# A change to a kernel

A Trainium2 kernel in raw Bass. Each change is traced through the code before it is run; then its result is given, and at the end why.

## The inputs

From the reference program:

~~~python
kernel_name = 'mk_adaln_ffn_d1_seqx_r8_42eab4'
~~~

The reference program's inputs, by name, type and shape:

~~~text
x: float32 [64, 32, 512]
cond_128: float32 [64, 128]
L0_cond_W0: float32 [128, 128]
L0_cond_b0: float32 [128]
L0_cond_W1: float32 [128, 128]
L0_cond_b1: float32 [128]
L0_cond_W2: float32 [128, 8]
L0_cond_b2: float32 [8]
L0_cond_weight: float32 [8, 32, 32, 1]
L0_cond_bias_k: float32 [8, 32]
L0_ffn_gate_w: float32 [512, 8]
L0_ffn_up_w: float32 [512, 1024]
L0_ffn_down_w: float32 [1024, 512]
L0_ffn_fc1_w: float32 [512, 256]
L0_ffn_fc2_w: float32 [256, 512]
L0_ffn_expert_w: float32 [256, 256]
L0_ffn_ln_gamma: float32 [512]
L0_ffn_ln_beta: float32 [512]
~~~

## The kernel

This version passes the check below. Parts that the changes do not touch are left out, as marked.

~~~python
import concourse.bass as bass
from concourse import mybir
from contextlib import ExitStack
def adaln_ffn_kernel(
    nc: bass.Bass,
    x: bass.AP,
    mlp: bass.AP,
    kernels: bass.AP,
    latents: bass.AP,
    experts: bass.AP,
    up_w: bass.AP,
    down_w: bass.AP,
    affine: bass.AP,
    out: bass.AP,
):
    fp32 = mybir.dt.float32
    f32r = mybir.dt.float32r
    ALU = mybir.AluOpType
    ACT = mybir.ActivationFunctionType
    AX = mybir.AxisListType
    NB, C, HID = x.shape
    D = mlp.shape[0]
    K = mlp.shape[1] - NB - 2 * D - 2
    LO, K2 = slice(0, K), 2 * K
    ONE_BITS = 0x3F800000
    INT = up_w.shape[1]
    LAT = experts.shape[0]
    NE = latents.shape[1] - LAT
    P = 128
    G = P // C
    NT = NB // G
    TB = 4
    TOK = TB * P
    NBLK = NT // TB
    HC, IC, LC = HID // P, INT // P, LAT // P
    FIRST, REST = slice(0, LAT + HID // 2), slice(LAT + HID // 2, LAT + HID)
    EPS = 1e-5
    WB = 4
    UP_COLS = [(0, 1), (1, 1), (2, 2), (4, 2), (6, 2)]
    DNC = IC // 4
    UP_BANK = [m % WB for m in range(IC)]
    LAT_BANK = [0, 1]
    GATE_BANK = 2
    MIX_BANK = [3, 5, 7, 0]
# ... lines 45 to 52 left out
    aggb_dram = nc.dram_tensor("aggb_dram", (NB * C,), fp32).ap()
    ctx = ExitStack()
    with ctx:
        def sb(name, shape, dt=fp32):
            return ctx.enter_context(nc.sbuf_tensor(name, shape, dt))
        def sem(name):
            return ctx.enter_context(nc.semaphore(name))
# ... lines 60 to 81 left out
        out_buf = late[:, TB * HID:2 * TB * HID].rearrange("p (t n) -> p t n", t=TB)
        top8 = sb("top8", [P, TB, NE])
        top2 = sb("top2", [P, TB])
        stats = sb("stats", [P, 6])
        last_stats = sb("last_stats", [P, 2, 6])
        mv = sb("mv", [P, 2])
        rstd = sb("rstd", [P, 1])
        agg = sb("agg", [P, NT, C])
        mix = sb("mix", [P, TB, P])
        agg_b = sb("agg_b", [P, NB * C])
        affine_sb = sb("affine_sb", [P, 2, HID])
        gamma_b = affine_sb[:, 0, :]
        beta_b = affine_sb[:, 1, :]
        latents_sb = sb("latents_sb", [P, HC, LAT + NE])
        fc1_raw = latents_sb[:, :, 0:LAT]
        gate_raw = latents_sb[:, :, LAT:LAT + NE]
        experts_sb = sb("experts_sb", [P, LC, LAT + HID])
        expert_T = experts_sb[:, :, 0:LAT]
        fc2_raw = experts_sb[:, :, LAT:LAT + HID]
# ... lines 101 to 112 left out
        bias_sb = sb("bias_sb", [K2, C + K])
        bias_raw = bias_sb[:, 0:C]
        idle = sb("idle", [P, P], f32r)
        b2_rows = sb("b2_rows", [NB, K])
# ... lines 117 to 125 left out
        att = sb("att", [NB, 2, K])
        att_T = sb("att_T", [K2, NB])
        first_terms = relu_sq[:, :, :].rearrange("p a (t o k) -> p (a t) o k", o=C, k=K)
        next_terms = y_buf[:, :, :].rearrange("p a (t o k) -> p (a t) o k", o=C, k=K)
# ... lines 130 to 138 left out
        ident = sb("ident", [P, P])
# ... lines 140 to 144 left out
        ps = ctx.enter_context(nc.psum_tensor("ps", [P, 8, TOK], fp32))
        H1 = ps[:, 4, 0:2 * NB].rearrange("p (a b) -> p a b", a=2)
        H2 = ps[:, 4, 2 * NB:4 * NB].rearrange("p (a b) -> p a b", a=2)
        LOGIT = ps[0:NB, 2, 0:K]
        ATT_T = ps[0:K2, 4, 256:256 + NB]
        ATT_P = ps[:, 1, 0:NT * K].rearrange("p (t k) -> p t k", k=K)
        WEIGHT_T = ps[:, 5, 0:K * C]
        IDLE = ps[:, 0, 0:2 * P].rearrange("p (a n) -> p a n", a=2)
        GATE = ps[:, GATE_BANK, 0:P].rearrange("p (t r) -> p t r", t=TB)
        FIRST_BIAS = ps[:, 1, :]
        AGGB_ROWS = ps[0:NB, 0, 2 * P:2 * P + C]
        Q = [ps[:, 6, :], ps[:, 7, :]]
        SPREAD = ps[:, 3, 0:P]
        LAST = slice((TB - 1) * P, TB * P)
        lat_scaled = relu_sq[:, :, 0:P]
        def shared(t):
            return ps[:, 4 + t % 2, :]
        def routed(t):
            return ps[:, 6 + t % 2, :]
        def last_shared(half):
            return [shared(TB - 1), ps[:, LAT_BANK[0], :]][half][:, 0:HID // 2]
        mlp_loaded = [sem(f"mlp_loaded{i}") for i in range(2)]
        weight_loaded = sem("weight_loaded")
        bias_loaded = sem("bias_loaded")
# ... lines 169 to 178 left out
        const_ready = sem("const_ready")
# ... lines 180 to 189 left out
        attT_done = sem("attT_done")
        attT_copied = sem("attT_copied")
        sel_g_ready = sem("sel_g_ready")
        sel_ready = sem("sel_ready")
# ... lines 194 to 202 left out
        first_terms_ready = sem("first_terms_ready")
        first_agg_ready = sem("first_agg_ready")
        next_terms_ready = sem("next_terms_ready")
        next_agg_ready = sem("next_agg_ready")
        q_done = sem("q_done")
        q_hi_ready = sem("q_hi_ready")
        q_lo_ready = sem("q_lo_ready")
        attb_ready = sem("attb_ready")
        attb_hi_ready = [sem(f"attb_hi_ready{i}") for i in range(2)]
        attb_lo_ready = sem("attb_lo_ready")
        rows_done = sem("rows_done")
        rows_copied = sem("rows_copied")
        rows_stored = sem("rows_stored")
        aggb_loaded = sem("aggb_loaded")
        mix0_act = sem("mix0_act")
        mix0_dve = sem("mix0_dve")
        mix0_pool = sem("mix0_pool")
        up_hi_ready = sem("up_hi_ready")
        up_lo_ready = sem("up_lo_ready")
        fc1_hi_ready = sem("fc1_hi_ready")
        fc1_lo_ready = sem("fc1_lo_ready")
        down_hi_ready = sem("down_hi_ready")
        down_lo_ready = sem("down_lo_ready")
        mix_ready = sem("mix_ready")
        mix_done = sem("mix_done")
        h_ready = sem("h_ready")
        h_kept = sem("h_kept")
# ... lines 230 to 262 left out
        def wait_past(eng, semaphore, value):
            if not (isinstance(value, int) and value == 0):
                eng.wait_ge(semaphore, value)
        block = ctx.enter_context(nc.Block())
        @block.sync
        def _(sp):
# ... lines 269 to 290 left out
            def load_next_x(b):
                sp.wait_ge(mix_done, HC * (b + 1))
                sp.wait_ge(xbeta_ready, b + 1)
                sp.dma_start(x_cur[:, :, :], x_v[:, bass.ds((b + 1) * TB, TB), :]).then_inc(x_loaded, 16)
            def store_block(b, tiles=TB):
                for t in range(tiles):
                    sp.wait_ge(final_done, TB * b + t + 1)
                    sp.dma_start(out_v[:, bass.ds(b * TB + t, 1), :],
                                 out_buf[:, t:t + 1, :]).then_inc(stored[t], 16)
            with sp.Fori(0, NBLK - 1) as b:
# ... lines 301 to 303 left out
            for half in (0, 1):
                cols = slice(half * HID // 2, (half + 1) * HID // 2)
                sp.wait_ge(final_done, NT + half)
                sp.dma_start(out_v[:, NT - 1:NT, cols], out_buf[:, TB - 1:TB, cols]).then_inc(stored[TB - 1], 16)
            for t in range(TB - 1):
                sp.wait_ge(stored[t], 16 * NBLK)
            sp.wait_ge(stored[TB - 1], 16 * (NBLK + 1))
        @block.gpsimd
        def _(pool):
            nc.gpsimd.memset(ident[:, :], 0.0).then_inc(zeroed, 1)
            pool.wait_ge(zeroed, 1)
            nc.gpsimd.affine_select(out=ident[:, :], in_=ident[:, :], compare_op=ALU.not_equal, fill=1.0,
                                    base=0, pattern=[[-1, P]], channel_multiplier=1).then_inc(const_ready, 1)
            nc.gpsimd.memset(mix[:, :, :], 0.0).then_inc(const_ready, 1)
            nc.gpsimd.memset(half[:, :], -0.5).then_inc(const_ready, 1)
            nc.gpsimd.memset(bias_rows.bitcast(mybir.dt.uint32), 0).then_inc(const_ready, 1)
            pool.wait_ge(bias_loaded, 16)
            pool.wait_ge(attT_copied, 1)
            for part in (0, 1):
                cols = slice(part * TOK // 2, (part + 1) * TOK // 2)
                seqs = slice(part * TOK // C // 2, (part + 1) * TOK // C // 2)
                nc.gpsimd.tensor_tensor(
                    att_bias[:, cols].rearrange("k (b o) -> k b o", o=C),
                    att_T[:, seqs].unsqueeze(2).to_broadcast([K2, TOK // C // 2, C]),
                    bias_raw.unsqueeze(1).to_broadcast([K2, TOK // C // 2, C]),
                    ALU.mult).then_inc(attb_ready, 1)
            pool.wait_ge(const_ready, 4)
            pool.wait_ge(attb_ready, 2)
            pool.wait_ge(first_agg_ready, 1)
            r = slice((G - 1) * C, G * C)
            nc.gpsimd.tensor_copy(mix[r, 0:2, r], agg[r, 0:2, :]).then_inc(mix0_pool, 1)
            pool.wait_ge(mix0_pool, 1)
            for part in (0, 1):
                cols = slice(part * TOK // 2, (part + 1) * TOK // 2)
                pool.wait_ge(attb_hi_ready[part], 1)
                nc.gpsimd.tensor_tensor(bias_parts[LO, cols], att_bias[LO, cols], bias_parts[LO, cols].bitcast(fp32),
                                        ALU.subtract).then_inc(attb_lo_ready, 1)
            def next_mix(b):
                pool.wait_ge(mix_done, HC * (b + 1))
                pool.wait_ge(xbeta_ready, b + 1)
                pool.wait_ge(next_agg_ready, b + 1)
                for g in range(G):
                    if g > 0:
                        pool.wait_ge(mix_ready, G * b + g)
                    r = slice(g * C, (g + 1) * C)
                    nc.gpsimd.tensor_copy(mix[r, :, r], agg[r, bass.ds((b + 1) * TB, TB), :]).then_inc(mix_ready, 1)
            def x_plus_beta(b):
                pool.wait_ge(x_loaded, 16 * (b + 1))
                pool.wait_ge(final_done, TB * b)
                nc.gpsimd.tensor_tensor(x_beta, x_cur[:, :, :],
                                        beta_b.unsqueeze(1).to_broadcast([P, TB, HID]),
                                        ALU.add).then_inc(xbeta_ready, 1)
            def inverse_deviations(b):
                for t in range(TB):
                    pool.wait_ge(mv_done, 2 * (TB * b + t + 1))
                    nc.gpsimd.tensor_tensor(rstd[:, :], mv[:, 1:2], half[:, :], ALU.pow).then_inc(rstd_done, 1)
            pool.wait_ge(affine_loaded, 16)
            next_mix(0)
            pool.wait_ge(mix_ready, G)
            inverse_deviations(0)
            with pool.Fori(1, NBLK - 1) as b:
                x_plus_beta(b)
                next_mix(b)
                pool.wait_ge(mix_ready, G * (b + 1))
                inverse_deviations(b)
            x_plus_beta(NBLK - 1)
            inverse_deviations(NBLK - 1)
        @block.scalar
        def _(act):
            act.dma_start(weight_raw[:, :, :], weight_v).then_inc(weight_loaded, 16)
            act.dma_start(mlp_sb[:, NB + D:], mlp[:, NB + D:]).then_inc(mlp_loaded[1], 16)
            act.dma_start(bias_sb[:, :], kernels[0:K2, C * C:]).then_inc(bias_loaded, 16)
            act.wait_ge(dve_const, 2)
            nc.scalar.activation(warm[:, :], warm[:, :], ACT.Gelu).then_inc(warmed, 1)
# ... lines 378 to 388 left out
            act.wait_ge(inv_done, 1)
            nc.scalar.mul(att[:, :, :], att_exp[:, :].unsqueeze(1).to_broadcast([NB, 2, K]),
                          exp_inv[:, 0:1]).then_inc(att_done, 1)
            act.wait_ge(attT_done, 1)
            nc.scalar.copy(att_T[:, :], ATT_T).then_inc(attT_copied, 1)
            def split_up(i):
                m, n = UP_COLS[i]
                cols = slice(m * P, (m + n) * P)
                act.wait_ge(up_loaded[i], 16)
                nc.scalar.copy(up_hi[:, :, cols], up_raw[:, :, cols]).then_inc(up_hi_ready, n)
            def q_high(lc):
                act.wait_ge(q_done, lc + 1)
                nc.scalar.copy(q_hi[:, lc, :], Q[lc]).then_inc(q_hi_ready, 1)
            def mix_high(b):
                for c in range(HC):
                    act.wait_ge(h_ready, HC * (b - 1) + c + 1)
                    nc.scalar.copy(h_hi[:, c, :], h_sum[c]).then_inc(h_hi_ready, 1)
            def first_mix_high(c):
                act.wait_ge(h_kept, c + 1)
                nc.scalar.copy(h_hi[:, c, :], h_sum[c]).then_inc(h_hi_ready, 1)
            def bias_high(part):
                cols = slice(part * TOK // 2, (part + 1) * TOK // 2)
                act.wait_ge(attb_ready, part + 1)
                nc.scalar.copy(bias_parts[:, cols], att_bias[:, cols]).then_inc(attb_hi_ready[part], 1)
            def first_mix_tiles(pair):
                act.wait_ge(first_agg_ready, pair + 1)
                for g in ((0, 1, 2), (0, 1))[pair]:
                    r = slice(g * C, (g + 1) * C)
                    ts = slice(2 * pair, 2 * pair + 2)
                    nc.scalar.copy(mix[r, ts, r], agg[r, ts, :]).then_inc(mix0_act, 1)
            act.wait_ge(const_ready, 4)
            bias_high(0)
            first_mix_tiles(0)
            bias_high(1)
            first_mix_tiles(1)
            act.wait_ge(first_terms_ready, 2)
            nc.scalar.copy(att_P[:, :, :], ATT_P).then_inc(attP_copied, 1)
            split_up(0)
            act.wait_ge(bias_spread, 1)
            nc.scalar.copy(agg_b[:, 0:TOK], FIRST_BIAS).then_inc(bias_copied, 1)
            act.wait_ge(rows_done, 1)
            nc.scalar.copy(aggb_rows[:, :], AGGB_ROWS).then_inc(rows_copied, 1)
            split_up(1)
            for c in range(HC):
                first_mix_high(c)
            for i in range(2, len(UP_COLS)):
                split_up(i)
            act.wait_ge(latents_loaded, 16)
            nc.scalar.copy(fc1_hi[:, :, :], fc1_raw).then_inc(fc1_hi_ready, 1)
            def relu_square(b, m):
                act.wait_ge(up_done, IC * b + m + 1)
                wait_past(act, sq_lo_ready, IC * b + max(m - 1, 0))
                nc.scalar.activation(relu_sq[:, m % 2, :], ps[:, UP_BANK[m], :], ACT.Relu).then_inc(relu_done, 1)
                act.wait_ge(relu_done, IC * b + m + 1)
                nc.scalar.activation(relu_sq[:, m % 2, :], relu_sq[:, m % 2, :], ACT.Square).then_inc(square_done, 1)
            def latent_gate(b):
                for lc in range(LC):
                    act.wait_ge(lat_done, LC * b + lc + 1)
                    nc.scalar.copy(lat_hi[:, lc, :], ps[:, LAT_BANK[lc], :]).then_inc(lat_hi_ready, 1)
                act.wait_ge(gate_done, G * (b + 1))
                nc.scalar.copy(gate_rows[:, :, :], GATE).then_inc(gate_copied, 1)
            def scale_routed(b, tiles=TB):
                act.wait_ge(top2_done, b + 1)
                for t in range(tiles):
                    act.wait_ge(routed_done, TB * b + t + 1)
                    wait_past(act, final_done, TB * b + max(t - 1, 0))
                    nc.scalar.mul(y_buf[:, t % 2, :], routed(t), top2[:, t:t + 1]).then_inc(scaled_done, 1)
            def down_high(i):
                ks = slice(i * DNC, (i + 1) * DNC)
                act.wait_ge(down_loaded[i], 16)
                nc.scalar.copy(down_hi[:, ks, :], down_raw[:, ks, :]).then_inc(down_hi_ready, 1)
            for m in range(IC):
                relu_square(0, m)
# ... lines 462 to 481 left out
            act.wait_ge(spread_done, 1)
            nc.scalar.copy(spread_sb, SPREAD).then_inc(spread_copied, 1)
            for lc in range(LC):
                act.wait_ge(lat_scaled_ready, lc + 1)
                nc.scalar.copy(lat_hi[:, lc, LAST], lat_scaled[:, lc, :]).then_inc(last_hi_ready, 1)
            scale_routed(NBLK - 1, TB - 1)
        @block.vector
        def _(dve):
            nc.vector.memset(idle[:, :].bitcast(mybir.dt.uint32), ONE_BITS).then_inc(dve_const, 1)
            nc.vector.memset(warm[:, :], 0.0).then_inc(dve_const, 1)
            nc.vector.memset(weight_pad, 0.0).then_inc(padded, 1)
            nc.vector.memset(repeat[:, :, :], 0.0).then_inc(padded, 1)
            nc.vector.memset(ones[:, :].bitcast(mybir.dt.uint32), ONE_BITS).then_inc(dve_const, 1)
            dve.wait_ge(const_ready, 1)
            nc.vector.tensor_reduce(sel_g[:, :], ident[0:NB, 0:NB].rearrange("b (t g) -> b g t", g=G), AX.X,
                                    ALU.add).then_inc(sel_g_ready, 1)
            nc.vector.tensor_reduce(in_tile[:, :], ident[0:NB, 0:NB].rearrange("b (t g) -> b t g", g=G), AX.X,
                                    ALU.add).then_inc(sel_g_ready, 1)
            dve.wait_ge(sel_g_ready, 1)
            nc.vector.tensor_copy(sel[0:NB, :, :], sel_g[:, :].unsqueeze(2).to_broadcast([NB, G, C])).then_inc(sel_ready, 1)
            dve.wait_ge(padded, 2)
            nc.vector.tensor_copy(repeat[0:C, :, :], ident[0:C, 0:C].unsqueeze(1).to_broadcast([C, G, C])
                                  ).then_inc(repeat_ready, 1)
            nc.vector.memset(sel[NB:P, :, :], 0.0).then_inc(padded, 1)
            nc.vector.memset(att_tiles[NB:P, :, :], 0.0).then_inc(padded, 1)
            dve.wait_ge(weight_loaded, 16)
            nc.vector.transpose(weight_t[:, :, :].rearrange("i k o -> i (k o)"),
                                weight_raw[:, :, :].rearrange("o k i -> o (k i)")).then_inc(weight_t_ready, 1)
            dve.wait_ge(logit_done, 1)
            dve.wait_ge(b2_loaded, 16)
            nc.vector.tensor_tensor(logit_sb[:, :], LOGIT, b2_rows[:, :], ALU.add).then_inc(logit_ready, 1)
            dve.wait_ge(logit_ready, 1)
            nc.vector.tensor_reduce(neg_max[:, :], logit_sb[:, :], AX.X, ALU.max, negate=True).then_inc(max_done, 1)
            dve.wait_ge(exp_done, 1)
            nc.vector.reciprocal(exp_inv[:, :], exp_sum[:, :]).then_inc(inv_done, 1)
            dve.wait_ge(inv_done, 1)
            dve.wait_ge(sel_g_ready, 2)
            nc.vector.scalar_tensor_tensor(
                out=att_tiles[0:NB, :, :], in0=att_exp[:, :].unsqueeze(1).to_broadcast([NB, NT, K]),
                scalar=exp_inv[:, 0:1], in1=in_tile[:, :].unsqueeze(2).to_broadcast([NB, NT, K]),
                op0=ALU.mult, op1=ALU.mult).then_inc(att_tiles_ready, 1)
            dve.wait_ge(weightT_done, 1)
            nc.vector.tensor_copy(weight_T[:, :, :], WEIGHT_T.rearrange("p (k o) -> p o k", o=C)
                                  ).then_inc(weightT_copied, 1)
            dve.wait_ge(weightT_copied, 1)
            dve.wait_ge(attP_done, 1)
            for pair in (0, 1):
                ts = slice(2 * pair, 2 * pair + 2)
                nc.vector.tensor_tensor(
                    first_terms[:, ts, :, :], weight_T[:, :, :].unsqueeze(1).to_broadcast([P, 2, C, K]),
                    ATT_P[:, ts, :].unsqueeze(2).to_broadcast([P, 2, C, K]), ALU.mult).then_inc(first_terms_ready, 1)
                dve.wait_ge(first_terms_ready, pair + 1)
                nc.vector.tensor_reduce(agg[:, ts, :], first_terms[:, ts, :, :], AX.X, ALU.add
                                        ).then_inc(first_agg_ready, 1)
            def split_up(m, n=1):
                cols = slice(m * P, (m + n) * P)
                dve.wait_ge(up_hi_ready, m + n)
                nc.vector.tensor_tensor(up_lo[:, :, cols], up_raw[:, :, cols],
                                        up_hi[:, :, cols].bitcast(fp32), ALU.subtract).then_inc(up_lo_ready, n)
            def q_low(lc):
                dve.wait_ge(q_hi_ready, lc + 1)
                nc.vector.tensor_tensor(q_lo[:, lc, :], Q[lc], q_hi[:, lc, :].bitcast(fp32),
                                        ALU.subtract).then_inc(q_lo_ready, 1)
            def mix_bias(b, c):
                dve.wait_ge(mix_done, HC * b + c + 1)
                nc.vector.tensor_tensor(h_sum[c], ps[:, MIX_BANK[c], :],
                                        agg_b[:, bass.ds(b * TOK, TOK)], ALU.add).then_inc(h_ready, 1)
            def first_mix_bias(c):
                if c >= 2:
                    dve.wait_ge(q_done, LC)
                dve.wait_ge(mix_done, c + 1)
                nc.vector.tensor_tensor(h_sum[c], ps[:, MIX0_BANK[c], :], agg_b[:, 0:TOK], ALU.add).then_inc(h_kept, 1)
            def first_mix_low(c):
                dve.wait_ge(h_hi_ready, c + 1)
                nc.vector.tensor_tensor(h_lo[:, c, :], h_sum[c], h_hi[:, c, :].bitcast(fp32),
                                        ALU.subtract).then_inc(h_lo_ready, 1)
            def spread_aggregate(b):
                if isinstance(b, int) and b == 0:
                    dve.wait_ge(attP_copied, 1)
                    dve.wait_ge(mix0_act, 5)
                else:
                    dve.wait_ge(mix_ready, G * b)
                nc.vector.tensor_tensor(
                    next_terms, weight_T[:, :, :].unsqueeze(1).to_broadcast([P, TB, C, K]),
                    att_P[:, bass.ds((b + 1) * TB, TB), :].unsqueeze(2).to_broadcast([P, TB, C, K]),
                    ALU.mult).then_inc(next_terms_ready, 1)
            def sum_aggregate(b):
                dve.wait_ge(next_terms_ready, b + 1)
                nc.vector.tensor_reduce(agg[:, bass.ds((b + 1) * TB, TB), :], next_terms, AX.X, ALU.add).then_inc(next_agg_ready, 1)
            def mix_low(b, c):
                dve.wait_ge(h_hi_ready, HC * b + c + 1)
                nc.vector.tensor_tensor(h_lo[:, c, :], h_sum[c], h_hi[:, c, :].bitcast(fp32),
                                        ALU.subtract).then_inc(h_lo_ready, 1)
            dve.wait_ge(const_ready, 2)
            dve.wait_ge(first_agg_ready, 2)
            for g in (2, 3):
                r = slice(g * C, (g + 1) * C)
                nc.vector.tensor_copy(mix[r, 2:TB, r], agg[r, 2:TB, :]).then_inc(mix0_dve, 1)
            split_up(0)
            dve.wait_ge(bias_copied, 1)
            first_mix_bias(0)
            split_up(1)
            first_mix_bias(1)
            first_mix_low(0)
            first_mix_bias(2)
            first_mix_low(1)
            first_mix_bias(3)
            first_mix_low(2)
            first_mix_low(3)
            split_up(2, 2)
            split_up(4, 2)
            split_up(6, 2)
            def split_square(b, m):
                dve.wait_ge(square_done, IC * b + m + 1)
                nc.vector.tensor_copy(sq_hi[:, m, :], relu_sq[:, m % 2, :]).then_inc(sq_hi_ready, 1)
                dve.wait_ge(sq_hi_ready, IC * b + m + 1)
                nc.vector.tensor_tensor(sq_lo[:, m, :], relu_sq[:, m % 2, :], sq_hi[:, m, :].bitcast(fp32),
                                        ALU.subtract).then_inc(sq_lo_ready, 1)
            def latent_low(b):
                for lc in range(LC):
                    dve.wait_ge(lat_hi_ready, LC * b + lc + 1)
                    nc.vector.tensor_tensor(lat_lo[:, lc, :], ps[:, LAT_BANK[lc], :],
                                            lat_hi[:, lc, :].bitcast(fp32), ALU.subtract).then_inc(lat_lo_ready, 1)
            def top_two(b):
                dve.wait_ge(gate_copied, b + 1)
                nc.vector.transpose(logits[:, :, :].rearrange("p t e -> p (t e)"),
                                    gate_rows[:, :, :].rearrange("p t r -> p (t r)")).then_inc(gate_turned, 1)
                dve.wait_ge(latents_loaded, 16)
                dve.wait_ge(gate_turned, b + 1)
                for t in range(TB):
                    nc.vector.max(out=top8[:, t, :], in_=logits[:, t, 0:NE]).then_inc(top8_done, 1)
                dve.wait_ge(top8_done, TB * (b + 1))
                nc.vector.tensor_tensor(top2[:, :], top8[:, :, 0], top8[:, :, 1], ALU.add).then_inc(top2_done, 1)
            def normalise(b, t):
                n = TB * b + t + 1
                y = y_buf[:, t % 2, :]
                dve.wait_ge(scaled_done, n)
                dve.wait_ge(shared_done, n)
                nc.vector.tensor_tensor(y, shared(t), y, ALU.add).then_inc(y_done, 1)
                dve.wait_ge(y_done, n)
                nc.vector.bn_stats(out=stats[:, :], in_=y).then_inc(stats_done, 1)
# ... lines 623 to 625 left out
                dve.wait_ge(mv_done, 2 * n - 1)
                nc.vector.tensor_scalar(mv[:, 1:2], mv[:, 1:2], EPS, None, ALU.add).then_inc(mv_done, 1)
                nc.vector.scalar_tensor_tensor(out=y, in0=y, scalar=mv[:, 0:1], in1=gamma_b,
                                               op0=ALU.subtract, op1=ALU.mult).then_inc(gamma_done, 1)
                dve.wait_ge(gamma_done, n)
                dve.wait_ge(rstd_done, n)
                dve.wait_ge(xbeta_ready, b + 1)
                wait_past(dve, stored[t], 16 * b)
                nc.vector.scalar_tensor_tensor(out=out_buf[:, t, :], in0=y, scalar=rstd[:, :],
                                               in1=x_beta[:, t, :], op0=ALU.mult,
                                               op1=ALU.add).then_inc(final_done, 1)
            def normalise_last():
                b, t = NBLK - 1, TB - 1
# ... lines 639 to 641 left out
                for i, cols in enumerate(halves):
                    dve.wait_ge(shared_done, n + i)
                    nc.vector.bn_stats(out=last_stats[:, i, :], in_=last_shared(i)).then_inc(stats_done, 1)
                    if i == 0:
                        dve.wait_ge(stats_done, n)
                        nc.vector.tensor_scalar(last_stats[:, 0, 2:3], last_stats[:, 0, 2:3], HID * EPS, None,
                                                ALU.add).then_inc(eps_added, 1)
                dve.wait_ge(eps_added, 1)
                dve.wait_ge(stats_done, n + 1)
                nc.vector.bn_aggr(out=mv[:, :], in_=last_stats[:, :, :]).then_inc(mv_done, 2)
                dve.wait_ge(mv_done, 2 * n)
                for i, cols in enumerate(halves):
                    nc.vector.scalar_tensor_tensor(out=y[:, cols], in0=last_shared(i), scalar=mv[:, 0:1],
                                                   in1=gamma_b[:, cols], op0=ALU.subtract,
                                                   op1=ALU.mult).then_inc(gamma_done, 1)
                dve.wait_ge(gamma_done, n + 1)
                dve.wait_ge(rstd_done, n)
                dve.wait_ge(xbeta_ready, b + 1)
                dve.wait_ge(stored[t], 16 * b)
                for cols in halves:
                    nc.vector.scalar_tensor_tensor(out=out_buf[:, t, cols], in0=y[:, cols], scalar=rstd[:, :],
                                                   in1=x_beta[:, t, cols], op0=ALU.mult,
                                                   op1=ALU.add).then_inc(final_done, 1)
            def down_low(i):
                ks = slice(i * DNC, (i + 1) * DNC)
                dve.wait_ge(down_hi_ready, i + 1)
                nc.vector.tensor_tensor(down_lo[:, ks, :], down_raw[:, ks, :], down_hi[:, ks, :].bitcast(fp32),
                                        ALU.subtract).then_inc(down_lo_ready, 1)
            def fc1_low():
                dve.wait_ge(fc1_hi_ready, 1)
                nc.vector.tensor_tensor(fc1_lo[:, :, :], fc1_raw, fc1_hi[:, :, :].bitcast(fp32),
                                        ALU.subtract).then_inc(fc1_lo_ready, 1)
            def first_x_plus_beta():
                dve.wait_ge(affine_loaded, 16)
                dve.wait_ge(first_x_loaded, 16)
                dve.wait_ge(x_loaded, 16)
                dve.wait_ge(down_hi_ready, 2)
                dve.wait_ge(down_lo_ready, 2)
                nc.vector.tensor_tensor(x_beta, x_cur[:, :, :], beta_b.unsqueeze(1).to_broadcast([P, TB, HID]),
                                        ALU.add).then_inc(xbeta_ready, 1)
            split_square(0, 0)
            spread_aggregate(0)
# ... lines 684 to 736 left out
            for lc in range(LC):
                nc.vector.tensor_tensor(lat_scaled[:, lc, :], ps[:, LAT_BANK[lc], LAST], spread_sb,
                                        ALU.mult).then_inc(lat_scaled_ready, 1)
            for lc in range(LC):
                dve.wait_ge(last_hi_ready, lc + 1)
# ... lines 742 to 747 left out
        def _(pe):
            def stay_warm(n):
                for i in range(n):
                    nc.tensor.matmul(IDLE, idle[:, :], idle[:, :].unsqueeze(1).to_broadcast([P, 2, P]),
                                     start=True, stop=True)
            def fold_expert(lc, half, m):
                cols = slice(half * HID // 2, (half + 1) * HID // 2)
                return nc.tensor.matmul(Q[lc][:, cols], expert_T[:, m, lc * P:(lc + 1) * P],
                                        fc2_raw[:, m, cols], start=(m == 0), stop=(m == LC - 1))
            pe.wait_ge(dve_const, 1)
            stay_warm(9)
            pe.wait_ge(const_ready, 1)
            pe.wait_ge(mlp_loaded[0], 16)
            nc.tensor.matmul(H1, w0_sb, cond_T.unsqueeze(1).to_broadcast([D, 2, NB]),
                             start=True, stop=True).then_inc(h1_done, 1)
            stay_warm(4)
            pe.wait_ge(dve_const, 3)
# ... lines 765 to 768 left out
            pe.wait_ge(gelu_done, 1)
            nc.tensor.matmul(H2, w1_sb, hid1[:, :].unsqueeze(1).to_broadcast([D, 2, NB]),
                             start=True, stop=True).then_inc(h2_done, 1)
            pe.wait_ge(weight_t_ready, 1)
            nc.tensor.matmul(WEIGHT_T, repeat[:, :, :].rearrange("j g i -> j (g i)"), weight_pad,
                             start=True, stop=True).then_inc(weightT_done, 1)
            pe.wait_ge(gelu_done, 2)
            nc.tensor.matmul(LOGIT, hid2[:, :], w2_sb, start=True, stop=True).then_inc(logit_done, 1)
            pe.wait_ge(experts_loaded[0], 16)
            fold_expert(0, 0, 0)
# ... lines 779 to 782 left out
            pe.wait_ge(att_tiles_ready, 1)
            nc.tensor.matmul(ATT_P.rearrange("p t k -> p (t k)"), sel[:, :, :].rearrange("b g i -> b (g i)"),
                             att_tiles[:, :, :].rearrange("b t k -> b (t k)"),
                             start=True, stop=True).then_inc(attP_done, 1)
            pe.wait_ge(att_done, 1)
            nc.tensor.transpose(ATT_T, att[:, :, :].rearrange("b a k -> b (a k)"),
                                ident[0:NB, 0:NB]).then_inc(attT_done, 1)
            pe.wait_ge(experts_loaded[LC], 16)
            fold_expert(0, 1, 0)
            fold_expert(0, 1, 1).then_inc(q_done, 1)
            fold_expert(1, 1, 0)
            fold_expert(1, 1, 1).then_inc(q_done, 1)
            pe.wait_ge(bias_loaded, 16)
            pe.wait_ge(attT_copied, 1)
            nc.tensor.matmul(AGGB_ROWS, att_T[0:K, :], bias_raw[0:K, :], start=True, stop=True).then_inc(rows_done, 1)
            def mix_chunk(b, c, bank):
                for t in range(TB):
                    last = nc.tensor.matmul(ps[:, bank, t * P:(t + 1) * P],
                                            x_cur[:, t, c * P:(c + 1) * P], mix[:, t, :], start=True, stop=True)
                last.then_inc(mix_done, 1)
            def first_mix_tiles(c, tiles):
                for t in tiles:
                    last = nc.tensor.matmul(ps[:, MIX0_BANK[c], t * P:(t + 1) * P], x_cur[:, t, c * P:(c + 1) * P],
                                            mix[:, t, :], start=True, stop=True)
                return last
            pe.wait_ge(first_x_loaded, 16)
            pe.wait_ge(mix0_pool, 1)
            pe.wait_ge(mix0_act, 3)
            for c in range(HC - 1):
                first_mix_tiles(c, (0, 1))
            pe.wait_ge(attb_lo_ready, 2)
            pe.wait_ge(attP_copied, 1)
            nc.tensor.matmul(FIRST_BIAS, ones[:, :], bias_rows, start=True, stop=True).then_inc(bias_spread, 1)
            first_mix_tiles(HC - 1, (0, 1))
            pe.wait_ge(x_loaded, 16)
            pe.wait_ge(mix0_act, 5)
            pe.wait_ge(mix0_dve, 2)
            for c in range(HC):
                first_mix_tiles(c, (2, 3)).then_inc(mix_done, 1)
            def three_products(dst, a_hi, a_lo, b_hi, b_lo, first, last):
                nc.tensor.matmul(dst, a_hi, b_hi, start=first, stop=False)
                nc.tensor.matmul(dst, a_hi, b_lo, start=False, stop=False)
                return nc.tensor.matmul(dst, a_lo, b_hi, start=False, stop=last)
            def up_chunk(m, c):
                cols = slice(m * P, (m + 1) * P)
                return three_products(ps[:, UP_BANK[m], :], up_hi[:, c, cols], up_lo[:, c, cols],
                                      h_hi[:, c, :], h_lo[:, c, :], c == 0, c == HC - 1)
            def up_first_block():
                pe.wait_ge(rows_copied, 1)
                pe.wait_ge(bias_copied, 1)
                for c in range(HC):
                    pe.wait_ge(h_hi_ready, c + 1)
                    for m in (0, 1):
                        cols = slice(m * P, (m + 1) * P)
                        pe.wait_ge(up_lo_ready, m + 1)
                        nc.tensor.matmul(ps[:, UP_BANK[m], :], up_hi[:, c, cols], h_hi[:, c, :],
                                         start=(c == 0), stop=False)
                        nc.tensor.matmul(ps[:, UP_BANK[m], :], up_lo[:, c, cols], h_hi[:, c, :],
                                         start=False, stop=False)
                    pe.wait_ge(h_lo_ready, c + 1)
                    for m in (0, 1):
                        last = nc.tensor.matmul(ps[:, UP_BANK[m], :], up_hi[:, c, m * P:(m + 1) * P], h_lo[:, c, :],
                                                start=False, stop=(c == HC - 1))
                        if c == HC - 1:
# ... lines 847 to 856 left out
            def up_product(b):
                for m in range(IC):
                    if m >= WB:
                        pe.wait_ge(relu_done, IC * b + m - WB + 1)
                    for c in range(HC):
                        if m == 0:
                            pe.wait_ge(h_hi_ready, HC * b + c + 1)
                            pe.wait_ge(h_lo_ready, HC * b + c + 1)
                        last = up_chunk(m, c)
                    last.then_inc(up_done, 1)
            def latent_product(b):
                for lc in range(LC):
                    cols = slice(lc * P, (lc + 1) * P)
                    pe.wait_ge(relu_done, IC * b + WB + lc + 1)
                    for c in range(HC):
                        last = three_products(ps[:, LAT_BANK[lc], :], fc1_hi[:, c, cols], fc1_lo[:, c, cols],
                                              h_hi[:, c, :], h_lo[:, c, :], c == 0, c == HC - 1)
                    last.then_inc(lat_done, 1)
            def gate_product(b):
                pe.wait_ge(relu_done, IC * b + WB + LC + 1)
                pe.wait_ge(h_kept, HC)
                last = [None] * G
                for c in range(HC):
                    tokens = h_sum[c].rearrange("p (t q r) -> p q t r", q=G, r=C)
                    for q in range(G):
                        last[q] = nc.tensor.matmul(ps[q * C:q * C + NE, GATE_BANK, 0:P], gate_raw[:, c, :],
                                                   tokens[:, q, :, :], start=(c == 0), stop=(c == HC - 1),
                                                   tile_position=(0, q * C))
                for q in range(G):
                    last[q].then_inc(gate_done, 1)
            def down_product(b, first_block=False, last_block=False):
                for t in range(TB):
# ... lines 889 to 920 left out
                    if last_block and t == 0:
                        pe.wait_ge(top2_done, NBLK)
                        nc.tensor.matmul(SPREAD, top2[:, TB - 1:TB].to_broadcast([P, P]), ident[:, :],
                                         start=True, stop=True).then_inc(spread_done, 1)
            def block_of(b, first_block=False, last_block=False):
                if first_block:
                    up_first_block()
                    pe.wait_ge(fc1_lo_ready, 1)
                else:
                    up_product(b)
                latent_product(b)
                gate_product(b)
                if not last_block:
                    pe.wait_ge(x_loaded, 16 * (b + 2))
                    pe.wait_ge(mix_ready, G * (b + 1))
                    pe.wait_ge(relu_done, IC * (b + 1))
                    mix_chunk(b + 1, 0, MIX_BANK[0])
                    if first_block:
                        pe.wait_ge(h_lo_ready, HC - 1)
                    else:
                        pe.wait_ge(y_done, TB * b)
                    mix_chunk(b + 1, 1, MIX_BANK[1])
                    if first_block:
                        pe.wait_ge(q_lo_ready, LC)
# ... lines 945 to 947 left out
                down_product(b, first_block, last_block)
            block_of(0, first_block=True)
            with pe.Fori(1, NBLK - 1) as b:
                block_of(b)
            block_of(NBLK - 1, last_block=True)
_OUTS = [((64, 32, 512), 'float32')]
def kernel(x, cond_128, L0_cond_W0, L0_cond_b0, L0_cond_W1, L0_cond_b1, L0_cond_W2, L0_cond_b2, L0_cond_weight,
# ... lines 955 to 982 left out
    for name, value in ins.items():
        v = _np.ascontiguousarray(value)
        arrays[f"in_{name}_dram"] = v
        args.append(nc.dram_tensor(f"in_{name}_dram", v.shape, _mybir.dt.from_np(v.dtype), kind="ExternalInput").ap())
    for i, (shape, dtype) in enumerate(_OUTS):
        dt = _mybir.dt.from_np(_np.dtype(dtype))
        args.append(nc.dram_tensor(f"out_{i}_dram", shape, dt, kind="ExternalOutput").ap())
# ... lines 990 to 994 left out
~~~

## The check

Each version is built for the chip and then run in the instruction-level simulator with its race detector on. The run must end, and the outputs must be finite and agree with the reference within bounds. A version can fail by a data race, a semaphore race, a deadlock, NaN or inf, wrong values, a read of memory that it has not written, or a refusal by the build. The simulator fills memory that was never written with NaN and refuses most reads of bytes that still belong to an earlier tile.

## Change 1, to the kernel above

~~~diff
--- before.py
+++ after.py
@@ -88,6 +88,7 @@
         rstd = sb("rstd", [P, 1])
         agg = sb("agg", [P, NT, C])
         mix = sb("mix", [P, TB, P])
+        own_seq = sb("own_seq", [P, G])
         agg_b = sb("agg_b", [P, NB * C])
         affine_sb = sb("affine_sb", [P, 2, HID])
         gamma_b = affine_sb[:, 0, :]
@@ -214,9 +215,8 @@
         rows_copied = sem("rows_copied")
         rows_stored = sem("rows_stored")
         aggb_loaded = sem("aggb_loaded")
-        mix0_act = sem("mix0_act")
-        mix0_dve = sem("mix0_dve")
-        mix0_pool = sem("mix0_pool")
+        own_seq_ready = sem("own_seq_ready")
+        mix0_ready = sem("mix0_ready")
         up_hi_ready = sem("up_hi_ready")
         up_lo_ready = sem("up_lo_ready")
         fc1_hi_ready = sem("fc1_hi_ready")
@@ -314,7 +314,6 @@
             pool.wait_ge(zeroed, 1)
             nc.gpsimd.affine_select(out=ident[:, :], in_=ident[:, :], compare_op=ALU.not_equal, fill=1.0,
                                     base=0, pattern=[[-1, P]], channel_multiplier=1).then_inc(const_ready, 1)
-            nc.gpsimd.memset(mix[:, :, :], 0.0).then_inc(const_ready, 1)
             nc.gpsimd.memset(half[:, :], -0.5).then_inc(const_ready, 1)
             nc.gpsimd.memset(bias_rows.bitcast(mybir.dt.uint32), 0).then_inc(const_ready, 1)
             pool.wait_ge(bias_loaded, 16)
@@ -327,12 +326,7 @@
                     att_T[:, seqs].unsqueeze(2).to_broadcast([K2, TOK // C // 2, C]),
                     bias_raw.unsqueeze(1).to_broadcast([K2, TOK // C // 2, C]),
                     ALU.mult).then_inc(attb_ready, 1)
-            pool.wait_ge(const_ready, 4)
             pool.wait_ge(attb_ready, 2)
-            pool.wait_ge(first_agg_ready, 1)
-            r = slice((G - 1) * C, G * C)
-            nc.gpsimd.tensor_copy(mix[r, 0:2, r], agg[r, 0:2, :]).then_inc(mix0_pool, 1)
-            pool.wait_ge(mix0_pool, 1)
             for part in (0, 1):
                 cols = slice(part * TOK // 2, (part + 1) * TOK // 2)
                 pool.wait_ge(attb_hi_ready[part], 1)
@@ -342,11 +336,10 @@
                 pool.wait_ge(mix_done, HC * (b + 1))
                 pool.wait_ge(xbeta_ready, b + 1)
                 pool.wait_ge(next_agg_ready, b + 1)
-                for g in range(G):
-                    if g > 0:
-                        pool.wait_ge(mix_ready, G * b + g)
-                    r = slice(g * C, (g + 1) * C)
-                    nc.gpsimd.tensor_copy(mix[r, :, r], agg[r, bass.ds((b + 1) * TB, TB), :]).then_inc(mix_ready, 1)
+                nc.gpsimd.tensor_tensor(mix[:, :, :].rearrange("p t (g o) -> p t g o", g=G),
+                                        agg[:, bass.ds((b + 1) * TB, TB), :].unsqueeze(2).to_broadcast([P, TB, G, C]),
+                                        own_seq[:, :].unsqueeze(1).unsqueeze(3).to_broadcast([P, TB, G, C]),
+                                        ALU.mult).then_inc(mix_ready, 1)
             def x_plus_beta(b):
                 pool.wait_ge(x_loaded, 16 * (b + 1))
                 pool.wait_ge(final_done, TB * b)
@@ -358,13 +351,14 @@
                     pool.wait_ge(mv_done, 2 * (TB * b + t + 1))
                     nc.gpsimd.tensor_tensor(rstd[:, :], mv[:, 1:2], half[:, :], ALU.pow).then_inc(rstd_done, 1)
             pool.wait_ge(affine_loaded, 16)
+            pool.wait_ge(own_seq_ready, 1)
             next_mix(0)
-            pool.wait_ge(mix_ready, G)
+            pool.wait_ge(mix_ready, 1)
             inverse_deviations(0)
             with pool.Fori(1, NBLK - 1) as b:
                 x_plus_beta(b)
                 next_mix(b)
-                pool.wait_ge(mix_ready, G * (b + 1))
+                pool.wait_ge(mix_ready, b + 1)
                 inverse_deviations(b)
             x_plus_beta(NBLK - 1)
             inverse_deviations(NBLK - 1)
@@ -410,28 +404,23 @@
                 cols = slice(part * TOK // 2, (part + 1) * TOK // 2)
                 act.wait_ge(attb_ready, part + 1)
                 nc.scalar.copy(bias_parts[:, cols], att_bias[:, cols]).then_inc(attb_hi_ready[part], 1)
-            def first_mix_tiles(pair):
-                act.wait_ge(first_agg_ready, pair + 1)
-                for g in ((0, 1, 2), (0, 1))[pair]:
-                    r = slice(g * C, (g + 1) * C)
-                    ts = slice(2 * pair, 2 * pair + 2)
-                    nc.scalar.copy(mix[r, ts, r], agg[r, ts, :]).then_inc(mix0_act, 1)
-            act.wait_ge(const_ready, 4)
+            act.wait_ge(const_ready, 3)
             bias_high(0)
-            first_mix_tiles(0)
             bias_high(1)
-            first_mix_tiles(1)
             act.wait_ge(first_terms_ready, 2)
             nc.scalar.copy(att_P[:, :, :], ATT_P).then_inc(attP_copied, 1)
-            split_up(0)
             act.wait_ge(bias_spread, 1)
             nc.scalar.copy(agg_b[:, 0:TOK], FIRST_BIAS).then_inc(bias_copied, 1)
+            split_up(0)
             act.wait_ge(rows_done, 1)
             nc.scalar.copy(aggb_rows[:, :], AGGB_ROWS).then_inc(rows_copied, 1)
+            first_mix_high(0)
             split_up(1)
-            for c in range(HC):
-                first_mix_high(c)
-            for i in range(2, len(UP_COLS)):
+            first_mix_high(1)
+            split_up(2)
+            first_mix_high(2)
+            first_mix_high(3)
+            for i in range(3, len(UP_COLS)):
                 split_up(i)
             act.wait_ge(latents_loaded, 16)
             nc.scalar.copy(fc1_hi[:, :, :], fc1_raw).then_inc(fc1_hi_ready, 1)
@@ -497,6 +486,8 @@
                                     ALU.add).then_inc(sel_g_ready, 1)
             nc.vector.tensor_reduce(in_tile[:, :], ident[0:NB, 0:NB].rearrange("b (t g) -> b t g", g=G), AX.X,
                                     ALU.add).then_inc(sel_g_ready, 1)
+            nc.vector.tensor_reduce(own_seq[:, :], ident[:, :].rearrange("p (g o) -> p g o", g=G), AX.X,
+                                    ALU.add).then_inc(own_seq_ready, 1)
             dve.wait_ge(sel_g_ready, 1)
             nc.vector.tensor_copy(sel[0:NB, :, :], sel_g[:, :].unsqueeze(2).to_broadcast([NB, G, C])).then_inc(sel_ready, 1)
             dve.wait_ge(padded, 2)
@@ -533,6 +524,12 @@
                 dve.wait_ge(first_terms_ready, pair + 1)
                 nc.vector.tensor_reduce(agg[:, ts, :], first_terms[:, ts, :, :], AX.X, ALU.add
                                         ).then_inc(first_agg_ready, 1)
+                dve.wait_ge(own_seq_ready, 1)
+                dve.wait_ge(first_agg_ready, pair + 1)
+                nc.vector.tensor_tensor(mix[:, ts, :].rearrange("p t (g o) -> p t g o", g=G),
+                                        agg[:, ts, :].unsqueeze(2).to_broadcast([P, 2, G, C]),
+                                        own_seq[:, :].unsqueeze(1).unsqueeze(3).to_broadcast([P, 2, G, C]),
+                                        ALU.mult).then_inc(mix0_ready, 1)
             def split_up(m, n=1):
                 cols = slice(m * P, (m + n) * P)
                 dve.wait_ge(up_hi_ready, m + n)
@@ -558,9 +555,8 @@
             def spread_aggregate(b):
                 if isinstance(b, int) and b == 0:
                     dve.wait_ge(attP_copied, 1)
-                    dve.wait_ge(mix0_act, 5)
                 else:
-                    dve.wait_ge(mix_ready, G * b)
+                    dve.wait_ge(mix_ready, b)
                 nc.vector.tensor_tensor(
                     next_terms, weight_T[:, :, :].unsqueeze(1).to_broadcast([P, TB, C, K]),
                     att_P[:, bass.ds((b + 1) * TB, TB), :].unsqueeze(2).to_broadcast([P, TB, C, K]),
@@ -572,23 +568,19 @@
                 dve.wait_ge(h_hi_ready, HC * b + c + 1)
                 nc.vector.tensor_tensor(h_lo[:, c, :], h_sum[c], h_hi[:, c, :].bitcast(fp32),
                                         ALU.subtract).then_inc(h_lo_ready, 1)
-            dve.wait_ge(const_ready, 2)
-            dve.wait_ge(first_agg_ready, 2)
-            for g in (2, 3):
-                r = slice(g * C, (g + 1) * C)
-                nc.vector.tensor_copy(mix[r, 2:TB, r], agg[r, 2:TB, :]).then_inc(mix0_dve, 1)
-            split_up(0)
             dve.wait_ge(bias_copied, 1)
             first_mix_bias(0)
+            split_up(0)
+            first_mix_bias(1)
             split_up(1)
-            first_mix_bias(1)
             first_mix_low(0)
             first_mix_bias(2)
             first_mix_low(1)
             first_mix_bias(3)
             first_mix_low(2)
             first_mix_low(3)
-            split_up(2, 2)
+            split_up(2)
+            split_up(3)
             split_up(4, 2)
             split_up(6, 2)
             def split_square(b, m):
@@ -792,9 +784,6 @@
             fold_expert(0, 1, 1).then_inc(q_done, 1)
             fold_expert(1, 1, 0)
             fold_expert(1, 1, 1).then_inc(q_done, 1)
-            pe.wait_ge(bias_loaded, 16)
-            pe.wait_ge(attT_copied, 1)
-            nc.tensor.matmul(AGGB_ROWS, att_T[0:K, :], bias_raw[0:K, :], start=True, stop=True).then_inc(rows_done, 1)
             def mix_chunk(b, c, bank):
                 for t in range(TB):
                     last = nc.tensor.matmul(ps[:, bank, t * P:(t + 1) * P],
@@ -806,18 +795,21 @@
                                             mix[:, t, :], start=True, stop=True)
                 return last
             pe.wait_ge(first_x_loaded, 16)
-            pe.wait_ge(mix0_pool, 1)
-            pe.wait_ge(mix0_act, 3)
+            pe.wait_ge(attT_copied, 1)
+            pe.wait_ge(mix0_ready, 1)
             for c in range(HC - 1):
                 first_mix_tiles(c, (0, 1))
             pe.wait_ge(attb_lo_ready, 2)
             pe.wait_ge(attP_copied, 1)
             nc.tensor.matmul(FIRST_BIAS, ones[:, :], bias_rows, start=True, stop=True).then_inc(bias_spread, 1)
-            first_mix_tiles(HC - 1, (0, 1))
             pe.wait_ge(x_loaded, 16)
-            pe.wait_ge(mix0_act, 5)
-            pe.wait_ge(mix0_dve, 2)
-            for c in range(HC):
+            pe.wait_ge(mix0_ready, 2)
+            first_mix_tiles(0, (2, 3)).then_inc(mix_done, 1)
+            pe.wait_ge(bias_loaded, 16)
+            nc.tensor.matmul(AGGB_ROWS, att_T[0:K, :], bias_raw[0:K, :], start=True, stop=True).then_inc(rows_done, 1)
+            for c in range(1, HC):
+                if c == HC - 1:
+                    first_mix_tiles(c, (0, 1))
                 first_mix_tiles(c, (2, 3)).then_inc(mix_done, 1)
             def three_products(dst, a_hi, a_lo, b_hi, b_lo, first, last):
                 nc.tensor.matmul(dst, a_hi, b_hi, start=first, stop=False)
@@ -932,7 +924,7 @@
                 gate_product(b)
                 if not last_block:
                     pe.wait_ge(x_loaded, 16 * (b + 2))
-                    pe.wait_ge(mix_ready, G * (b + 1))
+                    pe.wait_ge(mix_ready, b + 1)
                     pe.wait_ge(relu_done, IC * (b + 1))
                     mix_chunk(b + 1, 0, MIX_BANK[0])
                     if first_block:
~~~

### Trace

**Step 1. Hunks in order.**
- New SBUF `own_seq` [P, G], 16 bytes of data per partition.
- `mix0_act`, `mix0_dve` and `mix0_pool` give way to `own_seq_ready` and `mix0_ready`.
- Pool loses the `mix` memset, so `const_ready` now ends at 3. It also loses `wait_ge(const_ready, 4)`, `wait_ge(first_agg_ready, 1)`, a `mix` copy and the `mix0_pool` wait.
- `next_mix` becomes one 4-D multiply with one `mix_ready`. The Pool waits become 1 and b + 1.
- ACT loses its `mix` copies, waits for `const_ready` 3, and interleaves `split_up` with `first_mix_high`.
- DVE builds `own_seq`, writes `mix` per pair, drops the `mix0_act` wait and its own `mix` copies, waits `mix_ready, b`, reorders its splits and divides `split_up(2, 2)`.
- - PE moves AGGB_ROWS (bank 0) and the c = 3 tiles (0,1), waits `mix0_ready`, moves its `attT_copied` wait behind `first_x_loaded`, and in `block_of` waits `mix_ready, b + 1`.

**Step 2. Values in mix.** x is (64, 32, 512), so C = 32, G = 4, NT = 16, NBLK = 4, HC = 4. `ident[:, :].rearrange("p (g o) -> p g o")` reduced over o gives 1 where p // 32 == g, else 0. The product puts agg[p, t, o] at mix[p, t, 32g + o] for the own g and 0 elsewhere. All 128 columns of every t are written, so the removed memset leaves nothing unwritten. Pair 0 fills t = 0, 1 and pair 1 fills t = 2, 3. The factors are finite, and multiplication by 1 is exact.

**Step 3. Operand legality.** The DVE shapes are [P, 2, G, C], three free dims. The unchanged `first_terms` multiply on the same engine uses [P, 2, C, K], the same rank with broadcasts in the same places. On Pool, the output is [P, 4, 4, 32] and own_seq [P, 1, 4, 1] expands to it. All are fp32 in SBUF, which GpSimd may access; no PSUM operand appears. Every operand starts at partition 0, so the different-quadrant hazard of two SBUF inputs on VectorE does not arise.

**Step 4. const_ready.** The increments are affine_select, half and bias_rows: 3. ACT waits for 3, DVE and PE for 1. Can the half memset meet the wait for 1 before ident is whole? The Trainium skill's GPSIMD reference says completion needs all eight cores, and each core begins the next instruction only after its share of the previous one. The first completion is therefore affine_select's. No printed wait for 4 is left.

**Step 5. Pool's removed const wait.** Does `ALU.pow` read `half` with only program order behind its memset? Pool waits `attb_hi_ready[part]`, which ACT raises in `bias_high` after `act.wait_ge(const_ready, 3)`. All three memory writes are thus finished before Pool goes on. The same chain covers `bias_parts[LO, cols]` against the memset of `bias_rows`, and PE's read after `attb_lo_ready` 2.

**Step 6. First mix on DVE.** `own_seq` is reduced after `const_ready` 1; its reader has `dve.wait_ge(own_seq_ready, 1)`. The read of agg has `dve.wait_ge(first_agg_ready, pair + 1)`: 1, then 2. The second pass writes different slices of first_terms and agg. PE reads tiles 0,1 after `mix0_ready` 1 and tiles 2,3 after 2. One engine raises it, once per pair, in order.

**Step 7. mix reuse.** next_mix(0) waits `mix_done` 4. PE's increments are now c = 0, then c = 1, 2, 3. Tiles (0,1) of c = 3 are issued before its (2,3), and matmuls complete in program order, so value 4 covers all reads of mix. The DVE writes precede PE's reads, so WAW with Pool is ordered too. x_cur is reloaded only after the same 4. first_mix_bias(3) waits 4 and sees both halves of its bank.

**Step 8. mix_ready.** After next_mix(0), (1), (2) it stands at 1, 2, 3. PE in block 0 waits 1, block 1 waits 2, block 2 waits 3; block 3 does not wait. Pool waits 1, then 2 and 3. `spread_aggregate(1)` waits 1 and `(2)` waits 2. Pool reads own_seq after `own_seq_ready`. Readers of agg slices are ordered by `next_agg_ready` b + 1.

**Step 9. spread_aggregate(0).** The lost `mix0_act` wait guarded no range written here: it writes y_buf and later agg[:, 4:8], while the first mix reads agg[:, 0:4]. `attP_copied` is still awaited. For relu_sq, ACT's first Relu waits up_done, which follows PE's `mix0_ready` 2 wait, hence both reductions of first_terms.

**Step 10. PSUM before the first mix.** The old mix0_act wait implied ACT had passed its ATT_T copy in bank 4; PE now waits `attT_copied` before the tiles. ACT's gelu reads of H1 and H2 feed the attention that precedes that copy. DVE's LOGIT (bank 2) and WEIGHT_T (bank 5) reads precede mix0_ready through `logit_ready` and `weightT_copied`. MIX0_BANK is not printed. Bank 1 holds FIRST_BIAS, whose content had to outlive the old c = 3 tiles; bank 0 tiles (2,3) would have overwritten AGGB_ROWS at columns 256:288 with no wait in the passing order; banks 6 and 7 hold Q until `q_lo_ready`. That leaves banks 2 to 5.

**Step 11. Moved AGGB_ROWS.** It writes bank 0 while ACT may read bank 1 (FIRST_BIAS) and DVE a mix bank: different banks. Its inputs have `attT_copied` and `bias_loaded`. `up_first_block` writes banks 0 and 1 after `rows_copied` and `bias_copied`. It now sits behind `x_loaded` 16; the sync engine's loading lines are left out, so whether that DMA waits on rows is not visible.

**Step 12. Deadlock walk.** ACT: bias_high 0 and 1, att_P after first_terms 2. PE: tiles, FIRST_BIAS, tiles (2,3) of c = 0, mix_done 1, AGGB_ROWS. ACT: bias_copied, split_up(0), rows_copied. DVE: bias 0 gives h_kept 1. ACT: high(0), split_up(1). DVE: split_up(0) needs up_hi 1, bias 1 gives h_kept 2, split_up(1) needs up_hi 2, low(0) needs h_hi 1. ACT: high(1), split_up(2) brings up_hi to 4, high(2) after h_kept 3, and high(3) after 4. DVE: bias(2), low(1), bias(3), low(2), low(3). Each wait is met by something earlier on the other queue.

**Step 13. Split counts.** DVE split_up(2) waits up_hi 3 and split_up(3) waits 4; ACT jumps 2 to 4 after copying both chunks. up_lo then counts 1, 2, 3, 4, 6, 8, with every column group written once. The SBUF names behind h_sum and up_raw lie in left-out lines; no printed alias makes the earlier writes collide.

**Step 14. Weighing.** No fault was found. The riskiest new access is Pool's whole-tile overwrite of mix, closed by `pool.wait_ge(mix_done, HC * (b + 1))`; next comes Pool's read of `half`, closed through `act.wait_ge(const_ready, 3)`. Remaining doubt lies in unseen load order and aliases. The version is expected to pass.

Verdict before the run: it passes the check (chance of passing: 85 in 100).

### Result

The version passed the check. It also gave the right result on a Trainium2 chip.

## Why change 1 passed

A near version failed with a data race:

~~~text
PsumBankConflict: PSUM bank conflict (core 0): PE WRITE(ps) and the earlier Activation READ(ps) both use PSUM bank 4, partitions 0-31, and nothing orders them: the earlier instruction is Activation instruction #10 and engine PE is only synchronized with Activation instructions through #9.
Prior Instruction I-259 : ACT TensorCopy wait:S[attT_done]>=1 out=[dt.float32@att_T_set:[[64, 16], [1, 64]]] in=[dt.float32@ps_set+2304:[[4096, 16], [1, 64]]]  update:S[attT_copied]++1
[cut]
~~~

From that version to this one:

~~~diff
--- before.py
+++ after.py
@@ -796,4 +796,5 @@
                 return last
             pe.wait_ge(first_x_loaded, 16)
+            pe.wait_ge(attT_copied, 1)
             pe.wait_ge(mix0_ready, 1)
             for c in range(HC - 1):
@@ -806,5 +807,4 @@
             first_mix_tiles(0, (2, 3)).then_inc(mix_done, 1)
             pe.wait_ge(bias_loaded, 16)
-            pe.wait_ge(attT_copied, 1)
             nc.tensor.matmul(AGGB_ROWS, att_T[0:K, :], bias_raw[0:K, :], start=True, stop=True).then_inc(rows_done, 1)
             for c in range(1, HC):
~~~

The riskiest point is PSUM bank 4. ACT copies ATT_T out of it with `nc.scalar.copy(att_T[:, :], ATT_T).then_inc(attT_copied, 1)`, and PE soon writes first-mix tiles. In the kernel before the change, PE passed `pe.wait_ge(attT_copied, 1)` ahead of AGGB_ROWS, before any mix tile. `mix0_act` was raised by ACT after that copy and `mix0_pool` by Pool after its own `attT_copied` wait, so both also covered it.

The change moves AGGB_ROWS later and replaces those waits by `mix0_ready`, which DVE raises. DVE's chain runs through exp, attP and weightT, and none of these needs the ATT_T copy.

The near version had the wait only before AGGB_ROWS, after tiles had been issued. Its message names the ACT read at `ps_set+2304` (4 × 512 + 256, which is ATT_T) and says PE was synchronized only through Activation #9, while the copy is #10. The PE write is not named, but it must be a first-mix tile: after the transpose into ATT_T and before `pe.wait_ge(attb_lo_ready, 2)`, which implies the copy through Pool's `attT_copied` wait, PE writes only Q (banks 6 and 7) and the tiles of `first_mix_tiles`. Here the wait stands before the tiles and supplies the missing edge.

The deciding rule is that two engines on one PSUM bank and quadrant must be ordered. It comes from the message, and the Trainium skill's PSUM page states the same. The new `mix` values and counts hold too: every column is written, and `mix_ready` rises once per `next_mix` call.

The trace in hindsight. Step 10 decided it: it found that the lost `mix0_act` wait implied the ATT_T copy, and closed this with PE's `attT_copied` wait before the tiles. It did not rank this among the riskiest places in step 14, which named Pool's overwrite of `mix` and the read of `half`.

Step 3 is false in "broadcasts in the same places". `own_seq` is broadcast in two dims, by `.unsqueeze(1).unsqueeze(3)`, the innermost included; the `first_terms` operands are each broadcast in one dim.

Step 10's bank set 2 to 5 was inferred, as MIX0_BANK is left out; the near message confirms only a PE write in bank 4. Steps 11 and 13 left load order and aliases open. The pass settles these for the simulator, and the chip run gave the right result.

To carry over. When a PE wait moves later or an ACT-raised semaphore is replaced by a DVE-raised one, list the PSUM reads the old waits implied were finished, and check that each still has a wait before PE's first write to that bank.
